# A change to a kernel

A Trainium2 kernel in Tile for eight cores. Each change is traced through the code before it is run; then its result is given, and at the end why.

## The inputs

From the reference program:

~~~python
kernel_name = 'mk_xattn_ffn_d2_seqx_r4_950988'
~~~

The reference program's inputs, by name, type and shape, before any split over the cores:

~~~text
x: bfloat16 [2, 1024, 256]
ctx_768: bfloat16 [2, 64, 192]
L0_xattn_Wq: bfloat16 [256, 256]
L0_xattn_bq: bfloat16 [256]
L0_xattn_Wk: bfloat16 [192, 256]
L0_xattn_bk: bfloat16 [256]
L0_xattn_Wv: bfloat16 [192, 256]
L0_xattn_bv: bfloat16 [256]
L0_xattn_W1: bfloat16 [256, 512]
L0_xattn_b1: bfloat16 [512]
L0_xattn_W2: bfloat16 [512, 256]
L0_xattn_b2: bfloat16 [256]
L0_ffn_wi: bfloat16 [1024, 256]
L0_ffn_bi: bfloat16 [1024]
L0_ffn_wo: bfloat16 [256, 1024]
L0_ffn_bo: bfloat16 [256]
L0_ffn_lora_A: bfloat16 [8, 16, 256]
L0_ffn_lora_B: bfloat16 [8, 1024, 16]
L0_ffn_gate_w: bfloat16 [8, 256]
L0_ffn_gate_b: bfloat16 [8]
L1_xattn_Wq: bfloat16 [256, 256]
L1_xattn_bq: bfloat16 [256]
L1_xattn_Wk: bfloat16 [192, 256]
L1_xattn_bk: bfloat16 [256]
L1_xattn_Wv: bfloat16 [192, 256]
L1_xattn_bv: bfloat16 [256]
L1_ffn_weight: bfloat16 [256, 256]
L1_ffn_disha: bfloat16 [64, 256]
~~~

## The kernel

This version passes the check below.

~~~python
import concourse.tile as tile
from concourse import mybir
import concourse.bass as bass
from concourse.libnrt import PhysicalAddress, get_dma_mask_from_physical, logical_to_physical_core_id
ACTF = mybir.ActivationFunctionType
ALU = mybir.AluOpType
AX = mybir.AxisListType
BF = mybir.dt.bfloat16
F32 = mybir.dt.float32
EPS = 1e-5
ORDER = (
    "xcp.0.1.s S.0.0 v0 ws qm.1 mx.0.0 S.0.1 v0c.s sc_.0.1 qc.1.s mx.0.1 sc_.0.0 S.1.0 pb wsub mx.1.0 mT.0 S.1.1 mTc.0.s wem "
    "mx.1.1 pbc.s pr.0.1 pr.0.0 wec.s two_ ex.0.1 mT.1 sndB kv mTc.1.v ex.0.0 sc_.1.1 kvc.v pr.1.1 pv.0 ex.1.1 yb.0 sc_.1.0 "
    "rd_.0 pr.1.0 o_.0 hb.1 ex.1.0 otr.0 hb.0 oc.0.v pv.1 h.0 rd_.1 o_.1 ib.0.0 hr.0.s ib.0.1 otr.1 y.0 oc.1.v h.1 x1_.0 "
    "bn.1.0 am hr.1.s yb.1 ag_.1.0 y.1 rstd.1.0 as_ norm.1.0 ib.1.1 x1_.1 xtr.1.0 ib.1.0 bn.1.1 xcp.1.0.s vcm ag_.1.1 asb "
    "rstd.1.1 im.0.0 vcc.s norm.1.1 g.0 xtr.1.1 im.0.1 xcp.1.1.v ta.0 g.1 im.1.0 vsa.0 tb.0.0 vse.0 im.1.1 tb.0.1 ta.1 zb.0 "
    "ltr.0 cm lc.0 cc_.s tb.1.0 il.0.0.0 vsb.0 il.0.1.0 r1.0.0.s tb.1.1 r1.0.1.v ltr.1 il.0.0.1 lc.1 il.0.1.1 r2.0.0 il.1.1.0 "
    "il.1.0.0 r2.0.1 r1.1.1.s z.0.0 r1.1.0.s vsa.1 il.1.1.1 z.0.1 vse.1 r2.1.1 il.1.0.1 x2_.0 r2.1.0 zb.1 xtr.2.0 bn.2.0 "
    "xcp.2.0.s z.1.0 vsb.1 z.1.1 ag_.2.0 rstd.2.0 wm.0 x2_.1 sm.0 xwc.0.s sa.0 xtr.2.1 bn.2.1 xcp.2.1.s se.0 sm.1 ag_.2.1 "
    "wm.1 rstd.2.1 rc.0 ptr.0 ptc.0.v xwc.1.s sa.1 om.0.0 om.0.1 x3_.0 se.1 y3_.0 ptr.1 bn.3.0 ptc.1.s rc.1 om.1.0 ag_.3.0 "
    "om.1.1 rstd.3.0 x3_.1 y3_.1 res_.0 bn.3.1 ag_.3.1 rstd.3.1 res_.1 "
)
def input_shard_spec():
    eight = ("core_a", "core_b", "hbm")
    return {
        "x": ("core_a", ("core_b", "hbm"), None),
        "ctx_768": ("core_a", None, None),
        "L0_ffn_wi": (eight, None),
        "L0_ffn_wo": (None, eight),
        "L0_ffn_lora_A": (eight, None, None),
        "L0_ffn_lora_B": (None, eight, None),
        "L0_ffn_gate_w": (eight, None),
        "L1_ffn_weight": (eight, None),
        "L1_ffn_disha": (None, eight),
        "L1_xattn_Wq": (eight, None),
    }
def kernel(tc, ins, outs):
    nc = tc.nc
    out = outs[0]
    sy, sc, gp, ve = nc.sync, nc.scalar, nc.gpsimd, nc.vector
    with (
        tc.sbuf_pool(name="const", bufs=1) as cp,
        tc.sbuf_pool(name="work", bufs=1) as wp,
        tc.psum_pool(name="ps", bufs=1) as pp,
    ):
        pid = nc.sync.partition_id()
        wallA = wp.tile([128, 8, 290], BF, name="wallA")
        wallB = wp.tile([128, 8, 512], BF, name="wallB")
        every = [wp.tile([128, 8, 256], BF, name="every%d" % t) for t in range(2)]
        pieces = ((0, 0, 128), (1, 0, 48), (1, 48, 96), (1, 96, 128))
        with tc.collective(replica_groups=[list(range(8))], shared_outs=[e[:] for e in every] + [wallA[:], wallB[:]], sems=len(pieces) + 2) as cc:
            with tc.manual_schedule(engines=None):
                res = body(tc, ins, cp, wp, pp, cc, wallA, wallB)
            for arm in tc.SwitchCoreId([mybir.EngineType.Pool], n=128):
                rank = arm.logical % 8
                if rank == 0:
                    cc.wait_entry_barrier(synchronizes=[e[:] for e in every])
                    for sem, (t, lo, hi) in zip(cc.sems[2:], pieces):
                        cc.wait_inc(sem, 3 * 16 + 4 * 8, acquire=[every[t][lo:hi]])
                    continue
                pa = PhysicalAddress.from_phys(logical_to_physical_core_id(arm.logical - rank, arm.node_id_4), node_id=arm.node_id_4)
                mask = get_dma_mask_from_physical(arm.pa.phys, pa.phys)
                for sem, (t, lo, hi) in zip(cc.sems[2:], pieces):
                    cc.remote_dma(every[t][lo:hi, rank, :], res[t][lo:hi, :], remote_sem=sem, pid=pa.pnc, routing_id=pa.rid, dma_engine_mask=mask)
        with tc.If(pid == 0):
            outv = out.rearrange("b (q t p) d -> t p (b q) d", p=128, t=2)
            for t, lo, hi in pieces:
                if lo == 0:
                    sy.dma_start(out=outv[t][:, 0, :], in_=res[t][:])
                sy.dma_start(out=outv[t][lo:hi, 1:8, :], in_=every[t][lo:hi, 1:8, :])
def body(tc, ins, cp, wp, pp, cc, wallA, wallB):
    nc = tc.nc
    sy, sc, gp, ve = nc.sync, nc.scalar, nc.gpsimd, nc.vector
    sc.preload_act_table_set("natural_log_exp_and_others")
    def wide():
        return pp.tile([128, 512], F32, name="wide", tag="wide", bufs=4)
    def rot():
        return pp.tile([128, 512], F32, name="rot", tag="rot", bufs=4)
    def trp():
        return pp.tile([128, 8, 128], BF, name="trp", tag="rot", bufs=4)
    def load(eng, shape, src, name):
        t = cp.tile(shape, BF, name=name)
        eng.dma_start(out=t[:], in_=src if isinstance(src, bass.AP) else src[:, :])
        return t
    def mm(o, l, r, start, stop):
        nc.tensor.matmul(o, lhsT=l, rhs=r, start=start, stop=stop)
    def macc(o, l, r, start=False):
        nc.tensor.matmul(o, lhsT=l, rhs=r, start=start, stop=True, skip_group_check=True)
    def flat(ap):
        return ap.rearrange("p a b -> p (a b)")
    def flat2(t):
        return t[:].rearrange("p j i d -> p (j i d)")
    def copy(eng, o, i):
        if eng is sc:
            sc.copy(out=o, in_=i)
        else:
            eng.tensor_copy(o, i)
    ident = cp.tile([128, 128], BF, name="ident")
    ve.memset(ident[:], 0.0)
    gp.affine_select(out=ident[:], in_=ident[:], compare_op=ALU.not_equal, fill=1.0, base=0, pattern=[[-1, 128]], channel_multiplier=1)
    def tr(o, i):
        k = i.shape[0]
        nc.tensor.transpose(o, i, ident[0:k, 0:k])
    x_sb = load(sy, [128, 2, 256], ins["x"][0].rearrange("(t p) d -> p t d", t=2), "x_sb")
    ctx = load(sc, [64, 192], ins["ctx_768"][0], "ctx")
    wk = load(sy, [96, 2, 256], ins["L0_xattn_Wk"].rearrange("(c p) h -> p c h", p=96), "wk")
    row = {}
    def rowtile(eng, names):
        t = cp.tile([128, sum(n for _, n in names)], BF, name="rows_" + names[0][0])
        eng.memset(t[:], 0.0)
        o = 0
        for k, n in names:
            row[k] = t[:, o:o + n]
            o += n
    def rowload(eng, k, full, n):
        eng.dma_start(out=row[k][0:1, :], in_=ins[full].rearrange("(o d) -> o d", o=1))
    ones = cp.tile([128, 256], BF, name="ones")
    ve.memset(ones[:, 0:128], 1.0)
    rowtile(ve, [("bk", 256), ("bq", 256)])
    rowtile(ve, [("bv", 256), ("bk1", 256), ("bv1", 256), ("bq1", 256)])
    rowload(sc, "bk", "L0_xattn_bk", 256)
    wis = load(sy, [128, 256], ins["L0_ffn_wi"], "wis")
    wq = load(sy, [128, 2, 256], ins["L0_xattn_Wq"].rearrange("(c p) h -> p c h", p=128), "wq")
    las = cp.tile([17, 256], BF, name="las")
    sy.dma_start(out=las[0:16, :], in_=ins["L0_ffn_lora_A"][0])
    sy.dma_start(out=las[16:17, :], in_=ins["L0_ffn_gate_w"][:, :])
    wv = load(sy, [96, 2, 256], ins["L0_xattn_Wv"].rearrange("(c p) h -> p c h", p=96), "wv")
    wos = load(sy, [128, 2, 128], ins["L0_ffn_wo"].rearrange("(c p) f -> p c f", p=128), "wos")
    lbs = load(sy, [128, 8, 16], ins["L0_ffn_lora_B"].rearrange("e p r -> p e r"), "lbs")
    wgt = load(sy, [32, 256], ins["L1_ffn_weight"], "wgt")
    dis = load(sy, [64, 32], ins["L1_ffn_disha"], "dis")
    wq1 = load(sy, [32, 256], ins["L1_xattn_Wq"], "wq1")
    rowload(sy, "bk1", "L1_xattn_bk", 256)
    wk1 = load(sy, [96, 2, 256], ins["L1_xattn_Wk"].rearrange("(c p) h -> p c h", p=96), "wk1")
    rowload(sy, "bv1", "L1_xattn_bv", 256)
    wv1 = load(sy, [96, 2, 256], ins["L1_xattn_Wv"].rearrange("(c p) h -> p c h", p=96), "wv1")
    rowload(sy, "bq1", "L1_xattn_bq", 256)
    w1 = load(sy, [128, 2, 512], ins["L0_xattn_W1"].rearrange("(c p) h -> p c h", p=128), "w1")
    w2 = load(sy, [128, 4, 256], ins["L0_xattn_W2"].rearrange("(c p) h -> p c h", p=128), "w2")
    twos = cp.tile([128, 128], BF, name="twos")
    epst = cp.tile([128, 1], F32, name="epst")
    ve.memset(epst[:], EPS)
    vaug = cp.tile([128, 8, 34], BF, name="vaug")
    ve.memset(vaug[:], 0.0)
    ve.memset(vaug[0:64, :, 32:33], 1.0)
    ve.memset(vaug[64:128, :, 33:34], 1.0)
    kmask = cp.tile([128, 8], BF, name="kmask")
    ve.tensor_reduce(out=kmask[:], in_=ident[:].rearrange("p (h d) -> p h d", d=16), axis=AX.X, op=ALU.max)
    sel = cp.tile([128, 16, 64], BF, name="sel")
    sc.copy(out=sel[:], in_=ident[:, 0:16].unsqueeze(2).to_broadcast([128, 16, 64]))
    wtile = wide()
    def warm(k, n=128):
        for _ in range(k):
            mm(wtile[:, 0:n], ones[:, 0:128], ident[:, 0:n], True, True)
    ctxT = cp.tile([96, 2, 2, 64], BF, name="ctxT")
    kblk = cp.tile([128, 2, 8, 64], BF, name="kblk")
    kT = cp.tile([128, 2, 64], BF, name="kT")
    def ctx_t():
        ps = trp()
        for c in range(2):
            tr(ps[0:96, c, 0:64], ctx[:, c * 96:(c + 1) * 96])
        copy(sc, ctxT[:], ps[0:96, 0:2, 0:64].unsqueeze(2).to_broadcast([96, 2, 2, 64]))
    kps = {}
    def key_bias():
        kps[0] = rot()
        for j in range(2):
            macc(kps[0][:, j * 64:(j + 1) * 64], row["bk"][:, j * 128:(j + 1) * 128], ones[:, 0:64], j == 0)
    def key_mm():
        for j in range(2):
            for c in range(2):
                macc(kps[0][:, j * 64:(j + 1) * 64], wk[:, c, j * 128:(j + 1) * 128], ctxT[:, c, 0, :])
        sc.mul(out=flat(kT[:]), in_=kps[0][:, 0:128], mul=0.25)
    def k_blk(j, eng):
        eng.tensor_tensor(out=kblk[:, j], in0=kT[:, j, :].unsqueeze(1).to_broadcast([128, 8, 64]), in1=kmask[:].unsqueeze(2).to_broadcast([128, 8, 64]), op=ALU.mult)
    def two(shape, name, dt=BF):
        return [wp.tile(shape, dt, name="%s_%d" % (name, t)) for t in range(2)]
    xn0, xn1 = two([128, 256], "xn0"), two([128, 256], "xn1")
    xT0, xT1, xT2 = (two([128, 2, 128], n) for n in ("xT0", "xT1", "xT2"))
    qT, nm, nmT = two([128, 2, 128], "qT"), two([128, 16], "nm"), two([128, 128], "nmT")
    for t in range(2):
        ve.memset(nmT[t][:], 0.0)
    P = two([128, 8, 128], "P")
    rd, o_sb, oT, hT = two([128, 8, 2], "rd", F32), two([128, 8, 2, 16], "o"), two([128, 2, 128], "oT"), two([128, 4, 128], "hT")
    x1, x2, x3, res = (two([128, 256], n) for n in ("x1", "x2", "x3", "res"))
    st, ag, rs = ([two(s, n + str(i), F32) for i in range(4)] for s, n in (([128, 6], "st"), ([128, 2], "ag"), ([128, 1], "rs")))
    m8, d8, e8, vs = two([128, 8], "m8", F32), two([128, 8], "d8", F32), two([128, 10], "e8", F32), two([128, 1], "vs", F32)
    ix, ixf = two([128, 8], "ix", mybir.dt.uint32), two([128, 2], "ixf", F32)
    tm, tmT = two([128, 2, 128], "tm"), two([128, 2, 128], "tmT")
    H1, H = ([two([128, 4, 128], n + str(i)) for i in range(2)] for n in ("H1", "H"))
    s1, n1, p1, pT = two([128, 64], "s1", F32), two([128, 3], "n1", F32), two([128, 64], "p1"), two([64, 128], "pT")
    ln = two([128, 1], "ln", F32)
    xw, y3 = two([128, 256], "xw", F32), two([128, 256], "y3", F32)
    steps = {}
    def step(fn):
        steps[fn.__name__] = fn
        return fn
    ps = {}
    def tr_into(tag, key, srcs, alloc=None):
        ps[key] = (alloc or trp)()
        for c, src in enumerate(srcs):
            tr(ps[key][0:src.shape[1], c, 0:src.shape[0]], src)
    def halves(ap):
        return [ap[:, c * 128:(c + 1) * 128] for c in range(2)]
    def ln_rstd(i, t):
        sc.activation(out=ln[t][:], in_=ag[i][t][:, 1:2], func=ACTF.Ln, bias=epst[:])
        sc.activation(out=rs[i][t][:], in_=ln[t][:], func=ACTF.Exp, scale=-0.5)
    def normed(i, t, src, xn):
        ve.tensor_scalar(out=xn[t][:], in0=src, scalar1=ag[i][t][:, 0:1], scalar2=rs[i][t][:], op0=ALU.subtract, op1=ALU.mult)
    XS = {0: [x_sb[:, t, :] for t in range(2)], 1: [x1[t][:] for t in range(2)], 2: [x2[t][:] for t in range(2)], 3: [x3[t][:] for t in range(2)]}
    XN, XT = {0: xn0, 1: xn1}, {0: xT0, 1: xT1, 2: xT2}
    @step
    def bn(e, i, t):
        ve.bn_stats(out=st[i][t][:], in_=XS[i][t])
    @step
    def ag_(e, i, t):
        ve.bn_aggr(out=ag[i][t][:], in_=st[i][t][:])
    @step
    def rstd(e, i, t):
        ln_rstd(i, t)
    @step
    def norm(e, i, t):
        normed(i, t, XS[i][t], XN[i])
    @step
    def xtr(e, i, t):
        tr_into("rot", ("xt", i, t), halves(XN[i][t][:] if i < 2 else x2[t][:]))
    @step
    def xcp(e, i, t):
        copy(e, XT[i][t][:], ps["xt", i, t][:, 0:2, :])
    @step
    def qb(e, t):
        p = ps["q", t] = rot()
        for j in range(2):
            macc(p[:, j * 128:(j + 1) * 128], row["bq"][:, j * 128:(j + 1) * 128], ones[:, 0:128], j == 0)
    @step
    def qm(e, t):
        for j in range(2):
            for c in range(2):
                macc(ps["q", t][:, j * 128:(j + 1) * 128], wq[:, c, j * 128:(j + 1) * 128], xT0[t][:, c, :])
    @step
    def qc(e, t):
        copy(e, flat(qT[t][:]), ps["q", t][:, 0:256])
    @step
    def S(e, t, j):
        p = ps["S", t, j] = wide()
        mm(p[:], qT[t][:, j, :], flat(kblk[:, j]), True, True)
    @step
    def mx(e, t, j):
        ve.tensor_reduce(out=nm[t][:, j * 8:(j + 1) * 8], in_=ps["S", t, j][:].rearrange("p (h k) -> p h k", k=64), axis=AX.X, op=ALU.max, negate=True)
    @step
    def mT(e, t):
        tr_into("rot", ("mT", t), [nm[t][:]])
    @step
    def mTc(e, t):
        copy(e, nmT[t][0:16, :], ps["mT", t][0:16, 0, :])
    @step
    def sc_(e, t, j):
        p = ps["sT", t, j] = wide()
        for a in range(4):
            macc(p[:, a * 128:(a + 1) * 128], flat(kblk[:, j, 2 * a:2 * a + 2, :]), qT[t][:, j, :], a == 0)
    @step
    def pr(e, t, j):
        for a in range(4):
            jp = j * 4 + a
            macc(ps["sT", t, j][:, a * 128:(a + 1) * 128], flat(sel[:, 2 * jp:2 * jp + 2, :]), nmT[t][:])
    @step
    def ex(e, t, j):
        sc.activation(out=flat(P[t][:, 4 * j:4 * j + 4, :]), in_=ps["sT", t, j][:], func=ACTF.Exp)
    @step
    def pv(e, t):
        p = ps["pv", t] = rot()
        for jp in range(8):
            mm(p[:, jp * 34:(jp + 1) * 34], P[t][:, jp, :], vaug[:, jp, :], True, True)
    @step
    def rd_(e, t):
        ve.reciprocal(out=rd[t][:], in_=ps["pv", t][:, 0:272].rearrange("p (j c) -> p j c", c=34)[:, :, 32:34])
    @step
    def o_(e, t):
        v = ps["pv", t][:, 0:272].rearrange("p (j c) -> p j c", c=34)
        ve.tensor_tensor(out=o_sb[t][:], in0=v[:, :, 0:32].rearrange("p j (i d) -> p j i d", i=2), in1=rd[t][:].unsqueeze(3).to_broadcast([128, 8, 2, 16]), op=ALU.mult)
    @step
    def otr(e, t):
        tr_into("rot", ("ot", t), halves(flat2(o_sb[t])))
    @step
    def oc(e, t):
        copy(e, oT[t][:], ps["ot", t][:, 0:2, :])
    @step
    def hb(e, t):
        p = ps["h", t] = wide()
        for f in range(4):
            macc(p[:, f * 128:(f + 1) * 128], row["b1"][:, f * 128:(f + 1) * 128], ones[:, 0:128], f == 0)
    @step
    def h(e, t):
        for f in range(4):
            for c in range(2):
                macc(ps["h", t][:, f * 128:(f + 1) * 128], w1[:, c, f * 128:(f + 1) * 128], oT[t][:, c, :])
    def relu(e, o, i):
        if e is sc:
            sc.activation(out=o, in_=i, func=ACTF.Relu)
        else:
            ve.tensor_scalar(out=o, in0=i, scalar1=0.0, scalar2=None, op0=ALU.max)
    @step
    def hr(e, t):
        relu(e, flat(hT[t][:]), ps["h", t][:])
    @step
    def yb(e, t):
        p = ps["y", t] = rot()
        mm(p[:, 0:256], ones[:, 0:128], row["b2"], True, False)
    @step
    def y(e, t):
        for f in range(4):
            mm(ps["y", t][:, 0:256], hT[t][:, f, :], w2[:, f, :], False, f == 3)
    @step
    def x1_(e, t):
        ve.tensor_tensor(out=x1[t][:], in0=ps["y", t][:, 0:256], in1=x_sb[:, t, :], op=ALU.add)
    def g3(t):
        return ps["g", t][:, 0:136].rearrange("p (e r) -> p e r", r=17)
    @step
    def g(e, t):
        ps["g", t] = rot()
        macc(g3(t)[:, :, 16], ones[:, 0:128], row["gb"], True)
        for c in range(2):
            macc(g3(t), xT1[t][:, c, :], wallA[:, :, 256 + c * 17:256 + (c + 1) * 17])
    @step
    def ta(e, t):
        ve.max(out=m8[t][:], in_=g3(t)[:, :, 16])
        ve.max_index(out=ix[t][:], in_max=m8[t][:], in_values=g3(t)[:, :, 16])
        ve.tensor_copy(ixf[t][:], ix[t][:, 0:2])
    @step
    def tb(e, t, k):
        ve.scalar_tensor_tensor(out=tm[t][:, k, :].rearrange("p (e r) -> p e r", r=16), in0=eio[:], scalar=ixf[t][:, k:k + 1], in1=g3(t)[:, :, 0:16], op0=ALU.is_equal, op1=ALU.mult)
    @step
    def vsa(e, t):
        ve.tensor_scalar(out=d8[t][:], in0=m8[t][:], scalar1=m8[t][:, 0:1], scalar2=None, op0=ALU.subtract)
    @step
    def vse(e, t):
        sc.activation(out=e8[t][:, 0:8], in_=d8[t][:], func=ACTF.Exp, accum_out=e8[t][:, 8:9])
    @step
    def vsb(e, t):
        ve.reciprocal(out=e8[t][:, 9:10], in_=e8[t][:, 8:9])
        ve.tensor_scalar(out=vs[t][:], in0=e8[t][:, 0:1], scalar1=e8[t][:, 1:2], scalar2=e8[t][:, 9:10], op0=ALU.add, op1=ALU.mult)
    @step
    def ltr(e, t):
        tr_into("rot", ("lt", t), [tm[t][:, k, :] for k in range(2)])
    @step
    def lc(e, t):
        copy(ve, tmT[t][:, 0, :], ps["lt", t][:, 0, :])
        ve.tensor_tensor(out=tmT[t][:, 1, :], in0=ps["lt", t][:, 1, :], in1=tmT[t][:, 0, :], op=ALU.subtract)
    @step
    def ib(e, t, b):
        p = ps["i", t, b] = wide()
        for i in range(4):
            f = 4 * b + i
            macc(p[:, i * 128:(i + 1) * 128], row["bi"][:, f * 128:(f + 1) * 128], ones[:, 0:128], i == 0)
    @step
    def im(e, t, b):
        for i in range(4):
            for c in range(2):
                macc(ps["i", t, b][:, i * 128:(i + 1) * 128], wallA[:, 4 * b + i, c * 128:(c + 1) * 128], xT1[t][:, c, :])
    @step
    def il(e, t, b, k):
        for i in range(4):
            macc(ps["i", t, b][:, i * 128:(i + 1) * 128], wallB[:, 4 * b + i, 0:128], tmT[t][:, k, :])
    @step
    def r1(e, t, b):
        relu(e, flat(H1[b][t][:]), ps["i", t, b][:])
    @step
    def r2(e, t, b):
        ve.scalar_tensor_tensor(out=flat(H[b][t][:]), in0=ps["i", t, b][:], scalar=0.0, in1=flat(H1[b][t][:]), op0=ALU.max, op1=ALU.add)
    @step
    def zb(e, t):
        p = ps["z", t] = rot()
        mm(p[:, 0:256], twos[:], row["bo"], True, False)
    @step
    def z(e, t, b):
        for i in range(4):
            mm(ps["z", t][:, 0:256], H[b][t][:, i, :], wallB[:, 4 * b + i, 256:512], False, b == 1 and i == 3)
    @step
    def x2_(e, t):
        ve.scalar_tensor_tensor(out=x2[t][:], in0=ps["z", t][:, 0:256], scalar=vs[t][:], in1=x1[t][:], op0=ALU.mult, op1=ALU.add)
    @step
    def sm(e, t):
        p = ps["s", t] = rot()
        for c in range(2):
            mm(p[:, 0:64], xT2[t][:, c, :], a1[:, c, :], c == 0, c == 1)
    @step
    def sa(e, t):
        ve.scalar_tensor_tensor(out=s1[t][:], in0=ps["s", t][:, 0:64], scalar=rs[2][t][:], in1=c1[:], op0=ALU.mult, op1=ALU.add)
        ve.tensor_reduce(out=n1[t][:, 0:1], in_=s1[t][:], axis=AX.X, op=ALU.max, negate=True)
    @step
    def se(e, t):
        sc.activation(out=p1[t][:], in_=s1[t][:], func=ACTF.Exp, bias=n1[t][:, 0:1], accum_out=n1[t][:, 1:2])
    @step
    def ptr(e, t):
        tr_into("rot", ("p", t), [p1[t][:]])
    @step
    def ptc(e, t):
        copy(e, pT[t][:], ps["p", t][0:64, 0, :])
    @step
    def rc(e, t):
        ve.reciprocal(out=n1[t][:, 2:3], in_=n1[t][:, 1:2])
    @step
    def wm(e, t):
        p = ps["w", t] = rot()
        for c in range(2):
            mm(p[:, 0:256], xT2[t][:, c, :], weff(c), c == 0, c == 1)
    @step
    def xwc(e, t):
        copy(e, xw[t][:], ps["w", t][:, 0:256])
    @step
    def om(e, t, k):
        p = ps["o", t, k] = wide()
        mm(p[:, 0:256], pT[t][:], vcat[:, k * 256:(k + 1) * 256], True, True)
    @step
    def x3_(e, t):
        ve.scalar_tensor_tensor(out=x3[t][:], in0=ps["o", t, 0][:, 0:256], scalar=n1[t][:, 2:3], in1=x2[t][:], op0=ALU.mult, op1=ALU.add)
    @step
    def y3_(e, t):
        ve.scalar_tensor_tensor(out=y3[t][:], in0=ps["o", t, 1][:, 0:256], scalar=n1[t][:, 2:3], in1=xw[t][:], op0=ALU.mult, op1=ALU.add)
    @step
    def res_(e, t):
        ve.scalar_tensor_tensor(out=res[t][:], in0=y3[t][:], scalar=rs[3][t][:], in1=x3[t][:], op0=ALU.mult, op1=ALU.add)
    @step
    def two_(e):
        ve.memset(twos[:], 2.0)
    @step
    def v0(e):
        p = ps["v0"] = rot()
        macc(p[:, 0:256], ones[:, 0:128], row["bv"], True)
        for c in range(2):
            macc(p[:, 0:256], flat(ctxT[:, c]), wv[:, c, :])
    @step
    def v0c(e):
        v4 = ps["v0"][:, 0:256].rearrange("p (j i d) -> p j i d", i=2, d=16)
        copy(e, vaug[0:64, :, 0:16], v4[0:64, :, 0, :])
        copy(e, vaug[64:128, :, 16:32], v4[64:128, :, 1, :])
    mineA = cp.tile([128, 290], BF, name="mineA")
    mineB = cp.tile([128, 512], BF, name="mineB")
    def weff(c):
        return wallB[:, :, 128 + c * 32:128 + (c + 1) * 32]
    @step
    def pa(e):
        tr_into("rot", "pa", halves(wis[:]) + halves(las[:]))
    @step
    def pac(e):
        copy(e, mineA[:, 0:256], flat(ps["pa"][:, 0:2, :]))
        copy(e, mineA[:, 256:290].rearrange("p (c r) -> p c r", r=17), ps["pa"][:, 2:4, 0:17])
    def gather(wall, mine, sem, pattern="R p f -> S p R f"):
        inc = cc.remote_dma_broadcast_einops(wall[:], mine[:], remote_sem=sem, repeat=pattern)
        cc.wait_inc(sem, inc, acquire=[wall[:]])
    @step
    def sndA(e):
        gather(wallA, mineA, cc.sems[0])
    @step
    def sndB(e):
        gather(wallB, mineB, cc.sems[1])
    @step
    def pb(e):
        tr_into("rot", "pb", [wos[:, 0, :], wos[:, 1, :], flat(lbs[:])] + halves(wq1[:]))
    @step
    def pbc(e):
        copy(e, mineB[:, 256:512], flat(ps["pb"][:, 0:2, :]))
        copy(e, mineB[:, 0:128], ps["pb"][:, 2, :])
        copy(e, mineB[:, 192:256].rearrange("p (j r) -> p j r", r=32), ps["pb"][:, 3:5, 0:32])
    wsum = cp.tile([32, 1], F32, name="wsum")
    wjunk = cp.tile([32, 256], BF, name="wjunk")
    wcn = cp.tile([32, 256], BF, name="wcn")
    k1T = cp.tile([128, 2, 64], BF, name="k1T")
    v1T = cp.tile([128, 2, 64], BF, name="v1T")
    bq1b = cp.tile([128, 2, 128], BF, name="bq1b")
    vcat = cp.tile([64, 512], BF, name="vcat")
    aT = cp.tile([64, 256], BF, name="aT")
    ajunk = cp.tile([64, 256], BF, name="ajunk")
    asum = cp.tile([64, 1], F32, name="asum")
    a1 = cp.tile([128, 2, 64], BF, name="a1")
    c1 = cp.tile([128, 64], F32, name="c1")
    @step
    def ws(e):
        sc.activation(out=wjunk[:], in_=wgt[:], func=ACTF.Copy, scale=1.0 / 256, accum_out=wsum[:])
    @step
    def wsub(e):
        ve.tensor_scalar(out=wcn[:], in0=wgt[:], scalar1=wsum[:], scalar2=None, op0=ALU.subtract)
    @step
    def wem(e):
        p = ps["we"] = rot()
        for c in range(2):
            macc(p[:, c * 32:(c + 1) * 32], wcn[:, c * 128:(c + 1) * 128], ident[0:32, 0:32], c == 0)
        for c in range(2):
            macc(p[:, c * 32:(c + 1) * 32], flat(rep[:]), dis[:])
    @step
    def wec(e):
        copy(e, mineB[:, 128:192], ps["we"][:, 0:64])
    @step
    def kv(e):
        p = ps["kv"] = rot()
        for j in range(2):
            macc(p[:, j * 64:(j + 1) * 64], row["bk1"][:, j * 128:(j + 1) * 128], ones[:, 0:64], j == 0)
            macc(p[:, 128 + j * 64:128 + (j + 1) * 64], row["bv1"][:, j * 128:(j + 1) * 128], ones[:, 0:64])
            macc(p[:, 256 + j * 128:256 + (j + 1) * 128], row["bq1"][:, j * 128:(j + 1) * 128], ones[:, 0:128])
        for j in range(2):
            for c in range(2):
                macc(p[:, j * 64:(j + 1) * 64], wk1[:, c, j * 128:(j + 1) * 128], ctxT[:, c, 0, :])
                macc(p[:, 128 + j * 64:128 + (j + 1) * 64], wv1[:, c, j * 128:(j + 1) * 128], ctxT[:, c, 0, :])
    @step
    def kvc(e):
        p = ps["kv"]
        copy(e, flat(k1T[:]), p[:, 0:128])
        copy(e, flat(v1T[:]), p[:, 128:256])
        copy(e, flat(bq1b[:]), p[:, 256:512])
    @step
    def vcm(e):
        p = ps["vc"] = rot()
        macc(p[0:64, 0:256], ones[:, 0:64], row["bv1"], True)
        for c in range(2):
            macc(p[0:64, 0:256], ctxT[:, c, 0, :], wv1[:, c, :])
        for c in range(2):
            macc(p[0:64, 256:512], v1T[:, c, :], weff(c))
    @step
    def vcc(e):
        copy(e, vcat[:], ps["vc"][0:64, :])
    @step
    def am(e):
        p = ps["a"] = rot()
        for j in range(2):
            macc(p[0:64, 0:256], k1T[:, j, :], wallB[:, :, 192 + j * 32:192 + (j + 1) * 32], j == 0)
        for j in range(2):
            macc(p[:, 256:320], bq1b[:, j, :], k1T[:, j, :])
    @step
    def as_(e):
        sc.activation(out=ajunk[:], in_=ps["a"][0:64, 0:256], func=ACTF.Copy, scale=1.0 / 256, accum_out=asum[:])
    @step
    def asb(e):
        ve.tensor_scalar(out=aT[:], in0=ps["a"][0:64, 0:256], scalar1=asum[:], scalar2=None, op0=ALU.subtract)
        ve.tensor_copy(c1[:], ps["a"][:, 256:320])
    @step
    def cm(e):
        tr_into("rot", "cm", halves(aT[:]))
    @step
    def cc_(e):
        copy(e, a1[:], ps["cm"][:, 0:2, 0:64])
    def run(order):
        for word in order.split():
            name, *args = word.split(".")
            eng = {"v": ve, "s": sc}.get(args[-1] if args else None)
            if eng:
                args = args[:-1]
            steps[name](eng, *map(int, args))
    eio = cp.tile([128, 8, 16], F32, name="eio")
    rep = cp.tile([64, 2, 64], BF, name="rep")
    gp.memset(rep[:], -1.0 / 64)
    gp.affine_select(out=rep[:], in_=rep[:], compare_op=ALU.not_equal, fill=63.0 / 64, base=0, pattern=[[0, 2], [-1, 64]], channel_multiplier=1)
    rowtile(ve, [("b1", 512), ("b2", 256)])
    for k, full, n in (("bq", "L0_xattn_bq", 256), ("bv", "L0_xattn_bv", 256), ("b1", "L0_xattn_b1", 512), ("b2", "L0_xattn_b2", 256)):
        rowload(gp, k, full, n)
    warm(10)
    run("bn.0.0 ag_.0.0 rstd.0.0 bn.0.1 ag_.0.1")
    rowtile(ve, [("bo", 256), ("gb", 8)])
    ctx_t()
    run("rstd.0.1 norm.0.0")
    rowtile(ve, [("bi", 1024)])
    warm(3)
    key_bias()
    run("pa")
    key_mm()
    run("xtr.0.0 xcp.0.0.v norm.0.1 qb.0 qb.1 qm.0 pac.s qc.0.s")
    run("xtr.0.1")
    k_blk(0, ve)
    k_blk(1, ve)
    run("sndA")
    rowload(gp, "gb", "L0_ffn_gate_b", 8)
    rowload(gp, "bi", "L0_ffn_bi", 1024)
    rowload(gp, "bo", "L0_ffn_bo", 256)
    gp.iota(eio[:], pattern=[[1, 8], [0, 16]], base=0, channel_multiplier=0, allow_small_or_imprecise_dtypes=True)
    run(ORDER)
    return res
~~~

## The check

Each version is built for the chip and then run in the instruction-level simulator with its race detector on. The run must end, and the outputs must be finite and agree with the reference within bounds. A version can fail by a data race, a semaphore race, a deadlock, NaN or inf, wrong values, a read of memory that it has not written, or a refusal by the build. The simulator fills memory that was never written with NaN and refuses most reads of bytes that still belong to an earlier tile. Tile gives a tile its slot at its first write; tiles of one tag take their slots in the order in which the code first writes them, while other ready work may be reordered; a deadlock over slots is found when the kernel is built.

## Change 1, to the kernel above

~~~diff
--- before.py
+++ after.py
@@ -9,16 +9,16 @@
 F32 = mybir.dt.float32
 EPS = 1e-5
 ORDER = (
-    "xcp.0.1.s S.0.0 v0 ws qm.1 mx.0.0 S.0.1 v0c.s sc_.0.1 qc.1.s mx.0.1 sc_.0.0 S.1.0 pb wsub mx.1.0 mT.0 S.1.1 mTc.0.s wem "
-    "mx.1.1 pbc.s pr.0.1 pr.0.0 wec.s two_ ex.0.1 mT.1 sndB kv mTc.1.v ex.0.0 sc_.1.1 kvc.v pr.1.1 pv.0 ex.1.1 yb.0 sc_.1.0 "
-    "rd_.0 pr.1.0 o_.0 hb.1 ex.1.0 otr.0 hb.0 oc.0.v pv.1 h.0 rd_.1 o_.1 ib.0.0 hr.0.s ib.0.1 otr.1 y.0 oc.1.v h.1 x1_.0 "
-    "bn.1.0 am hr.1.s yb.1 ag_.1.0 y.1 rstd.1.0 as_ norm.1.0 ib.1.1 x1_.1 xtr.1.0 ib.1.0 bn.1.1 xcp.1.0.s vcm ag_.1.1 asb "
-    "rstd.1.1 im.0.0 vcc.s norm.1.1 g.0 xtr.1.1 im.0.1 xcp.1.1.v ta.0 g.1 im.1.0 vsa.0 tb.0.0 vse.0 im.1.1 tb.0.1 ta.1 zb.0 "
-    "ltr.0 cm lc.0 cc_.s tb.1.0 il.0.0.0 vsb.0 il.0.1.0 r1.0.0.s tb.1.1 r1.0.1.v ltr.1 il.0.0.1 lc.1 il.0.1.1 r2.0.0 il.1.1.0 "
-    "il.1.0.0 r2.0.1 r1.1.1.s z.0.0 r1.1.0.s vsa.1 il.1.1.1 z.0.1 vse.1 r2.1.1 il.1.0.1 x2_.0 r2.1.0 zb.1 xtr.2.0 bn.2.0 "
-    "xcp.2.0.s z.1.0 vsb.1 z.1.1 ag_.2.0 rstd.2.0 wm.0 x2_.1 sm.0 xwc.0.s sa.0 xtr.2.1 bn.2.1 xcp.2.1.s se.0 sm.1 ag_.2.1 "
-    "wm.1 rstd.2.1 rc.0 ptr.0 ptc.0.v xwc.1.s sa.1 om.0.0 om.0.1 x3_.0 se.1 y3_.0 ptr.1 bn.3.0 ptc.1.s rc.1 om.1.0 ag_.3.0 "
-    "om.1.1 rstd.3.0 x3_.1 y3_.1 res_.0 bn.3.1 ag_.3.1 rstd.3.1 res_.1 "
+    "xcp.0.1.v S.0.1 two_ qm.1 mx.0.1 S.0.0 qc.1.s sc_.0.1 v0 mx.0.0 S.1.1 v0c.s S.1.0 mx.1.1 mT.0 sc_.0.0 mTc.0.s mx.1.0 "
+    "pr.0.1 pr.0.0 ex.0.1 mT.1 mTc.1.v ex.0.0 sc_.1.0 pr.1.0 ws pv.0 sc_.1.1 ex.1.0 rd_.0 pr.1.1 wsub hb.1 o_.0 ex.1.1 wem "
+    "otr.0 hb.0 wec.v oc.0.v pv.1 pb rd_.1 h.0 pbc.v ib.0.1 o_.1 hr.0.s sndB ib.0.0 yb.0 otr.1 y.0 oc.1.v h.1 x1_.0 yb.1 kv "
+    "bn.1.0 hr.1.s ag_.1.0 kvc.v rstd.1.0 ib.1.0 y.1 norm.1.0 ib.1.1 x1_.1 xtr.1.0 bn.1.1 xcp.1.0.s g.0 ag_.1.1 im.0.1 "
+    "rstd.1.1 ta.0 am norm.1.1 vcm vsa.0 as_ tb.0.0 vse.0 tb.0.1 xtr.1.1 asb ltr.0 xcp.1.1.s im.0.0 vcc.s lc.0 g.1 vsb.0 "
+    "im.1.0 ta.1 im.1.1 vsa.1 tb.1.0 il.0.0.0 vse.1 il.0.1.0 tb.1.1 r1.0.0.s vsb.1 zb.0 ltr.1 zb.1 r1.0.1.s cm lc.1 il.0.0.1 "
+    "cc_.v r2.0.0 il.1.0.0 il.0.1.1 r1.1.0.s il.1.1.0 r2.0.1 z.0.0 r1.1.1.s il.1.0.1 il.1.1.1 r2.1.0 z.0.1 r2.1.1 z.1.0 x2_.0 "
+    "z.1.1 bn.2.0 xtr.2.0 ag_.2.0 x2_.1 xcp.2.0.s rstd.2.0 sm.0 bn.2.1 xtr.2.1 wm.0 sa.0 xcp.2.1.s xwc.0.s sm.1 ag_.2.1 se.0 "
+    "wm.1 rstd.2.1 rc.0 ptr.0 xwc.1.v ptc.0.s sa.1 om.0.0 om.0.1 x3_.0 se.1 bn.3.0 ptr.1 ptc.1.s rc.1 ag_.3.0 y3_.0 om.1.0 "
+    "rstd.3.0 om.1.1 x3_.1 res_.0 bn.3.1 ag_.3.1 y3_.1 rstd.3.1 res_.1 "
 )
 def input_shard_spec():
     eight = ("core_a", "core_b", "hbm")
@@ -125,6 +125,8 @@
     sy.dma_start(out=las[0:16, :], in_=ins["L0_ffn_lora_A"][0])
     sy.dma_start(out=las[16:17, :], in_=ins["L0_ffn_gate_w"][:, :])
     wv = load(sy, [96, 2, 256], ins["L0_xattn_Wv"].rearrange("(c p) h -> p c h", p=96), "wv")
+    w1 = load(sy, [128, 2, 512], ins["L0_xattn_W1"].rearrange("(c p) h -> p c h", p=128), "w1")
+    w2 = load(sy, [128, 4, 256], ins["L0_xattn_W2"].rearrange("(c p) h -> p c h", p=128), "w2")
     wos = load(sy, [128, 2, 128], ins["L0_ffn_wo"].rearrange("(c p) f -> p c f", p=128), "wos")
     lbs = load(sy, [128, 8, 16], ins["L0_ffn_lora_B"].rearrange("e p r -> p e r"), "lbs")
     wgt = load(sy, [32, 256], ins["L1_ffn_weight"], "wgt")
@@ -135,8 +137,6 @@
     rowload(sy, "bv1", "L1_xattn_bv", 256)
     wv1 = load(sy, [96, 2, 256], ins["L1_xattn_Wv"].rearrange("(c p) h -> p c h", p=96), "wv1")
     rowload(sy, "bq1", "L1_xattn_bq", 256)
-    w1 = load(sy, [128, 2, 512], ins["L0_xattn_W1"].rearrange("(c p) h -> p c h", p=128), "w1")
-    w2 = load(sy, [128, 4, 256], ins["L0_xattn_W2"].rearrange("(c p) h -> p c h", p=128), "w2")
     twos = cp.tile([128, 128], BF, name="twos")
     epst = cp.tile([128, 1], F32, name="epst")
     ve.memset(epst[:], EPS)
@@ -439,10 +439,16 @@
         return wallB[:, :, 128 + c * 32:128 + (c + 1) * 32]
     @step
     def pa(e):
-        tr_into("rot", "pa", halves(wis[:]) + halves(las[:]))
+        tr_into("rot", "pa", halves(wis[:]))
+    @step
+    def pl(e):
+        for c, src in enumerate(halves(las[:])):
+            tr(ps["pa"][:, 2 + c, 0:17], src)
     @step
     def pac(e):
         copy(e, mineA[:, 0:256], flat(ps["pa"][:, 0:2, :]))
+    @step
+    def plc(e):
         copy(e, mineA[:, 256:290].rearrange("p (c r) -> p c r", r=17), ps["pa"][:, 2:4, 0:17])
     def gather(wall, mine, sem, pattern="R p f -> S p R f"):
         inc = cc.remote_dma_broadcast_einops(wall[:], mine[:], remote_sem=sem, repeat=pattern)
@@ -521,9 +527,9 @@
     def am(e):
         p = ps["a"] = rot()
         for j in range(2):
-            macc(p[0:64, 0:256], k1T[:, j, :], wallB[:, :, 192 + j * 32:192 + (j + 1) * 32], j == 0)
-        for j in range(2):
-            macc(p[:, 256:320], bq1b[:, j, :], k1T[:, j, :])
+            macc(p[:, 256:320], bq1b[:, j, :], k1T[:, j, :], j == 0)
+        for j in range(2):
+            macc(p[0:64, 0:256], k1T[:, j, :], wallB[:, :, 192 + j * 32:192 + (j + 1) * 32])
     @step
     def as_(e):
         sc.activation(out=ajunk[:], in_=ps["a"][0:64, 0:256], func=ACTF.Copy, scale=1.0 / 256, accum_out=asum[:])
@@ -546,11 +552,11 @@
             steps[name](eng, *map(int, args))
     eio = cp.tile([128, 8, 16], F32, name="eio")
     rep = cp.tile([64, 2, 64], BF, name="rep")
-    gp.memset(rep[:], -1.0 / 64)
-    gp.affine_select(out=rep[:], in_=rep[:], compare_op=ALU.not_equal, fill=63.0 / 64, base=0, pattern=[[0, 2], [-1, 64]], channel_multiplier=1)
     rowtile(ve, [("b1", 512), ("b2", 256)])
     for k, full, n in (("bq", "L0_xattn_bq", 256), ("bv", "L0_xattn_bv", 256), ("b1", "L0_xattn_b1", 512), ("b2", "L0_xattn_b2", 256)):
         rowload(gp, k, full, n)
+    gp.memset(rep[:], -1.0 / 64)
+    gp.affine_select(out=rep[:], in_=rep[:], compare_op=ALU.not_equal, fill=63.0 / 64, base=0, pattern=[[0, 2], [-1, 64]], channel_multiplier=1)
     warm(10)
     run("bn.0.0 ag_.0.0 rstd.0.0 bn.0.1 ag_.0.1")
     rowtile(ve, [("bo", 256), ("gb", 8)])
@@ -561,10 +567,11 @@
     key_bias()
     run("pa")
     key_mm()
-    run("xtr.0.0 xcp.0.0.v norm.0.1 qb.0 qb.1 qm.0 pac.s qc.0.s")
-    run("xtr.0.1")
+    run("xtr.0.0 xcp.0.0.v norm.0.1 pac.s qb.0")
+    warm(2)
+    run("qm.0 xtr.0.1 pl qb.1 qc.0.s plc.s")
     k_blk(0, ve)
-    k_blk(1, ve)
+    k_blk(1, gp)
     run("sndA")
     rowload(gp, "gb", "L0_ffn_gate_b", 8)
     rowload(gp, "bi", "L0_ffn_bi", 1024)
~~~

### Trace

1. The diff, hunk by hunk.
- ORDER is rewritten: same step names, new sequence. Some copy engines swap: `xcp.0.1.v`, `wec.v`, `pbc.v`, `cc_.v`, `xwc.1.v`, `ptc.0.s`, `r1.1.*`. PSUM tags "rot" and "wide", four slots each.
- `w1` and `w2` loads move earlier on the sync queue. SBUF tiles only.
- `pa` is split into `pa` and `pl`, and `pac` into `pac` and `plc`. One PSUM tile `ps["pa"]`, and SBUF `mineA`.
- `am` issues the `p[:, 256:320]` pair first, now carrying the start flag.
- `rep` memset and select move after four gpsimd row loads.
- Preamble: `warm(2)` is added, `qb.1` moves later, `k_blk(1, gp)` replaces `k_blk(1, ve)`.

2. ORDER, rot slots. Does any fifth live tile precede a release?
- Preamble: ctx_t (R1, freed by its scalar copy), key bias (R2, freed by `sc.mul` in key_mm), pa (R3), xtr.0.0 (R4, freed by xcp.0.0.v), qb.0 (R5), xtr.0.1 (R6), qb.1 (R7).
- At qb.1 the live tiles are R3, R5, R6, R7: exactly four, since R1, R2 and R4 had their last readers earlier. `qc.0.s` and `plc.s` then free R5 and R3, and `xcp.0.1.v` frees R6. `qc.1.s` frees R7 before `v0`.
- Middle: v0, mT.0, mT.1 and pv.0 are each released early. wem and otr.0 overlap, then wec.v and oc.0.v. pv.1 with pb makes two. yb.0 and otr.1 make two; yb.1 and kv two.
- g.0, am, vcm make three; `tb.0.1` frees g.0 before xtr.1.1, so three again. `asb` frees am before ltr.0. g.1 comes after lc.0.
- Peak: zb.0, ltr.1, zb.1, cm are four, with g.1 freed by `tb.1.1` before zb.0. lc.1 and cc_.v release two, and x2_.0 a third before xtr.2.0.
- Last: sm.0, xtr.2.1, wm.0 are three, since x2_.1 and xcp.2.0.s precede them. sm.1, wm.1, ptr.0 are three. No fifth tile appears.

3. ORDER, wide slots. wtile ends at `warm(2)`. S.0.1 is freed by mx.0.1; S.0.0, sc_.0.1, then mx.0.0 frees S.0.0. S.1.1 and S.1.0 with sc_.0.1 make three; mx.1.1 frees one before sc_.0.0. sc_.1.0 and sc_.1.1 follow ex.0.1 and ex.0.0. hb.1 joins sc_.1.1 after ex.1.0. hb.0 follows ex.1.1; ib.0.1 makes three. `hr.0.s` precedes ib.0.0, so hb.1, ib.0.1, ib.0.0 remain. `hr.1.s` precedes ib.1.0, and ib.1.1 makes four. The four ib tiles end at r2, all before om.0.0. The last om tiles number at most four. No slot cycle results.

4. ORDER, producer before consumer. Does any step run before its source?
- First: `S.0.1` needs qT0 (qc.0.s) and kblk[:,1]; both precede it. mT.0 follows mx.0.1 and mx.0.0; mT.1 follows mx.1.1 and mx.1.0. pr.0.x follow mTc.0.s.
- Middle: `il.0.0.0`, `r1.0.0.s`, `il.0.0.1`, `r2.0.0` keep their order, and the other three (t,b) pairs do too: il.0.1.0, r1.0.1.s, il.0.1.1, r2.0.1, then il.1.0.0, r1.1.0.s, il.1.0.1, r2.1.0, and il.1.1.0, r1.1.1.s, il.1.1.1, r2.1.1. The relu therefore still sees the first expert's sum only. z.0.1 follows r2.0.1; z.1.1 follows r2.1.1.
- Sends: wec.v fills mineB 128:192, pbc.v fills 0:128 and 192:512, and sndB follows both. kvc precedes am and vcm; asb precedes cm; cc_.v precedes sm.0.
- Last: rstd.3.0 and y3_.0 precede res_.0; y3_.1 and rstd.3.1 precede res_.1. `two_` precedes zb. Every lookup finds its key.

5. Engine swaps. VectorE reads PSUM at any dtype, and ScalarE does too, as the Trainium skill's PSUM page states; the destinations are SBUF tiles. All are legal.

6. `w1`, `w2` are first read at h.0 and y.0 through their tiles, so the earlier DMA changes only timing.

7. The pa split. `pl` writes `ps["pa"][:, 2 + c, 0:17]` from `las` halves [17,128], giving [128,17] with identity `ident[0:k, 0:k]`, k=17: the region and shapes tr_into used. Does the PE write collide with `pac.s` reading the same bank? pac precedes pl in the code, and Tile orders same-bank accesses of two engines within a tensor, so pl waits for pac. Transposes clear bits, not other data; the odd count zeroes only element 17 of a block, unread. Can that PE wait deadlock? pac needs only pa's transposes, earlier on PE. Scalar order pac, qc.0, plc and PE order qm.0, xtr.0.1, pl agree. plc precedes `run("sndA")`, so all 290 columns of mineA are written: 256 by pac and 34 by plc. The names `pl`, `plc` are registered by `@step` and parse.

8. `am`. First matmul: output `p[:, 256:320]`, M=128, start at j=0. Per the Trainium skill's PSUM page, start clears bits over the whole bank on the quadrants written, here all four. j=1 adds. Then `p[0:64, 0:256]` at j=0 has no start: are bits clear there? The 256:320 writes set only their own columns, so 0:256 is clear; j=0 overwrites, j=1 adds. Partitions 64–127 of 256:320 no longer depend on an earlier tenant's bits. as_ and asb read 0:64 by 0:256 and all of 256:320, both written.

9. `rep` is still written before `wem`, the first reader, under the same name. Pool work around it is row loads into other tiles. This closes.

10. Preamble. `warm(2)` writes columns 0:128 of wtile, a wide bank with no reader, from written ones and ident; no slot contention, since S.0.1 is only the second wide tile.

11. `k_blk(1, gp)`: GpSimd tensor_tensor, kT and kmask in SBUF, bf16 output in SBUF, no PSUM operand. It is legal. kT comes from the scalar mul and kmask from a VectorE reduce, cross-engine edges that Tile tracks. `k_blk(0, ve)` writes a disjoint half. On Pool it stands before sndA, so S.0.1 does not wait on the collective. Do its neighbours hold it? The row loads and rep before it need nothing from it. The shared port costs time only.

12. Collective order. Pool runs sndA, row loads, iota, sndB. ib.0.1 on PE now precedes sndB in code and needs "bi", loaded after sndA. If sndA's wait holds Pool, it needs only other cores' sndA, whose inputs precede all this; no cycle through sndB. g.0 and am, readers of the walls, come after both sends.

13. Weighing. No fault has appeared on any path. The riskiest new access is `pl` writing the bank that `pac` reads; it closes because `pac.s` stands before `pl` in the run string and Tile serializes the bank. Next is the four-live peak at zb.0, ltr.1, zb.1, cm, closed by `tb.1.1` standing before zb.0. The forecast is that the version passes.

Verdict before the run: it passes the check (chance of passing: 90 in 100).

### Result

The version passed the check.

## Why change 1 passed

A near version read memory that it had not written, or went out of bounds:

~~~text
concourse.bass_interp.WorkerFailure: Worker process crashed during simulation: 1 (exit code 1), 2 (exit code 1), 3 (exit code 1), 4 (exit code 1), 5 (exit code 1), 6 (exit code 1), 8 (exit code 1)
Worker 1 raised RuntimeError: Attempt to read data for psum tensor rot_604 (id: 37) accessed memory that's potentially conflicting with
- rot_542 (line 78, id: 32)
(The other workers' errors are in this exception's `raise
~~~

From that version to this one:

~~~diff
--- before.py
+++ after.py
@@ -528,7 +528,7 @@
         p = ps["a"] = rot()
         for j in range(2):
-            macc(p[0:64, 0:256], k1T[:, j, :], wallB[:, :, 192 + j * 32:192 + (j + 1) * 32], j == 0)
-        for j in range(2):
-            macc(p[:, 256:320], bq1b[:, j, :], k1T[:, j, :])
+            macc(p[:, 256:320], bq1b[:, j, :], k1T[:, j, :], j == 0)
+        for j in range(2):
+            macc(p[0:64, 0:256], k1T[:, j, :], wallB[:, :, 192 + j * 32:192 + (j + 1) * 32])
     @step
     def as_(e):
~~~

The easiest place to break was `am`, where two groups share one 2 KiB bank: `p[0:64, 0:256]` and `p[:, 256:320]`. The deciding rule is the PSUM skill page's: on trn2 a start clears written-bits over the bank, but only in the 32-partition quadrants it writes. A matmul without start adds wherever a bit is still set.

The passing version starts on `macc(p[:, 256:320], bq1b[:, j, :], k1T[:, j, :], j == 0)`, which covers all four quadrants, so nothing left by an earlier tenant is added.

The near version started on `p[0:64, 0:256]`, two quadrants only. On partitions 64–127 the write to `p[:, 256:320]` could add to an old tile. The message fits: `rot_604` reads memory conflicting with `rot_542`. The message does not name the steps, but in code order, with `wtile` first, `kv` makes the 32nd PSUM tile and `am` the 37th, which are the ids printed for `rot_542` and `rot_604`. `kv` sets columns 256:512 on all quadrants.

The original kernel has the same `am` and passed. Likely its slot's previous tenant, such as `otr.0` or `yb.0`, had left those bits clear; the slot choice is not printed. The new ORDER puts `kv` three "rot" tiles before `am`. By the page, a chip would add stale sums without an error (not run).

The trace in hindsight. The forecast was right. Step 8 decided it: the start now clears "all four" quadrants and partitions 64–127 "no longer depend on an earlier tenant's bits". The near version's run confirms that risk.

Step 1 is false: it lists "`r1.1.*`" among engine swaps, yet `r1.1.1.s` and `r1.1.0.s` stay on scalar; the swap is `r1.0.1.v` to `r1.0.1.s`.

Step 13 ranks `pl` as "the riskiest new access", a judgement that the pass does not test; the near run shows that the `am` order was the exposed place.

Step 12's conditional about `sndA` holding Pool is settled by the wait's default: it holds no engine. The pass shows that the build found no deadlock over slots, which agrees with steps 2 and 3 but does not check each count.

To carry over. When a reorder changes which tile a PSUM slot held before, check that the first start in a shared bank writes every quadrant that later matmuls without start write.
